# A change to a kernel

A Trainium2 kernel in raw Bass. Each change is traced through the code before it is run; then its result is given, and at the end why.

## The inputs

From the reference program:

~~~python
kernel_name = 'mk_seq_postln_d2_jaxref_r4_19a700'
~~~

The reference program's inputs, by name, type and shape:

~~~text
L0_attn_x: float32 [4, 2048, 256]
L0_attn_Wqkvg: float32 [1024, 256]
L0_attn_bqkvg: float32 [1024]
L0_attn_wave_frequency: float32 [16]
L0_attn_wave_damping: float32 [16]
L0_attn_wave_phase: float32 [16]
L0_attn_field_coupling: float32 [16, 16]
L0_attn_Wout: float32 [256, 256]
L0_attn_bout: float32 [256]
L0_ffn_sim_matrix: float32 [256, 16]
L0_ffn_gates: float32 [16]
L0_ffn_q_proj: float32 [16, 256, 64]
L0_ffn_k_proj: float32 [16, 256, 64]
L0_ffn_v_proj: float32 [16, 256, 64]
L0_ffn_o_proj: float32 [16, 64, 256]
L1_attn_W_in: float32 [256, 1024]
L1_attn_conv_w: float32 [512, 1, 4]
L1_attn_conv_b: float32 [512]
L1_attn_W_x: float32 [512, 32]
L1_attn_W_dt: float32 [512, 512]
L1_attn_b_dt: float32 [512]
L1_attn_A_log: float32 [16]
L1_attn_D: float32 [512]
L1_attn_W_out: float32 [512, 256]
L1_ffn_router_indices: int32 [512, 2]
L1_ffn_routing_weights: float32 [512, 8]
L1_ffn_gate_up_proj: float32 [8, 256, 512]
L1_ffn_gate_up_proj_bias: float32 [8, 512]
L1_ffn_down_proj: float32 [8, 256, 256]
L1_ffn_down_proj_bias: float32 [8, 256]
~~~

## The kernel

This version passes the check below. Parts that the changes do not touch are left out, as marked.

~~~python
import math
from contextlib import ExitStack
import concourse.bass as bass
from concourse import mybir
F32 = mybir.dt.float32
BF16 = mybir.dt.bfloat16
I32 = mybir.dt.int32
ALU = mybir.AluOpType
ACT = mybir.ActivationFunctionType
AX = mybir.AxisListType
P = 128
BATCH, SEQ, D = 4, 2048, 256
# ... lines 13 to 19 left out
EXPERTS, EHD = 16, 64
# ... lines 21 to 27 left out
def build_program(nc, t, out):
# ... lines 29 to 32 left out
    with top:
# ... lines 34 to 51 left out
        def layer_norm(name, s, tok, xT=None, tiles=TILES, tr_bank=6):
# ... lines 53 to 59 left out
            class Steps:
# ... lines 61 to 79 left out
                def scale(dve, g):
                    dve.wait_ge(rstd_ready, g + 1)
                    for i in range(4 * g, 4 * g + 4):
                        last = dve.tensor_scalar(tok[:, i, :], tok[:, i, :], mv[:, i, 0:1], rstd[:, i:i + 1],
                                                 ALU.subtract, ALU.mult)
                    last.then_inc(norm_done, 1)
# ... lines 86 to 118 left out
def layer0(nc, t, out, top, tile, sem, sems, clear, bank, ident, ones, half_pow, layer_norm, kpad, x2_dram,
           x2T_dram):
    with ExitStack() as L:
# ... lines 122 to 134 left out
        with ExitStack() as s:
# ... lines 136 to 154 left out
            with nc.Block() as block:
# ... lines 156 to 187 left out
                def _(act):
                    act.wait_ge(small, 16 * 7)
                    act.mul(bg_half[:, :], bq[:, 3 * KC:4 * KC], 0.5)
                    act.activation(gate_sig[:, :], gts[:, :], ACT.Tanh, scale=0.5)
                    act.activation(sm[:, 0:1], damp[:, :], ACT.Abs).then_inc(a1, 1)
                    act.wait_ge(a1, 1)
                    act.activation(sm[:, 1:2], sm[:, 0:1], ACT.Exp, scale=-1.0).then_inc(a1, 1)
# ... lines 195 to 197 left out
                    act.activation(decay[:, :], tf[:, :], ACT.Exp, scale=sm[:, 3:4]).then_inc(a1, 1)
# ... lines 199 to 293 left out
def wave_branch(nc, t, b, s, tile, sem, bank, ident, tok, xT, wqkvg, bq, bg_half, bout, wout, toep, cct, dpad,
# ... lines 295 to 305 left out
    with nc.Block() as block:
# ... lines 307 to 333 left out
        def _(act):
            for u, (c, n) in enumerate(units):
# ... lines 336 to 344 left out
                act.activation(tmp[:, w, 4, :], g, ACT.Tanh, bias=bg_half[:, c:c + 1], scale=0.5)\
# ... lines 346 to 374 left out
    with nc.Block() as block:
# ... lines 376 to 421 left out
        def _(dve):
# ... lines 423 to 435 left out
            for g in range(TILES // 4):
# ... lines 437 to 440 left out
                if g:
                    ln1.scale(dve, g - 1)
            ln1.scale(dve, TILES // 4 - 1)
def head_mixture(nc, b, s, tile, sem, bank, ident, half_pow, tok, xT, wmoh, wo, simn, gate_sig, causal,
# ... lines 445 to 583 left out
    with ExitStack() as g:
# ... lines 585 to 587 left out
        scale = 1.0 / math.sqrt(EHD)
# ... lines 589 to 596 left out
        with nc.Block() as block:
# ... lines 598 to 632 left out
            def _(dve):
                def maximum(i):
# ... lines 635 to 640 left out
                    dve.tensor_scalar(mx[:, i:i + 1], mx[:, i:i + 1], -scale, None, ALU.mult).then_inc(mr, 1)
# ... lines 642 to 657 left out
            def _(act):
                for i in range(TILES):
                    width = (i + 1) * P
                    act.wait_ge(mr, i + 1)
                    act.activation(prob[:, i % 2, 0:width], bank(0, 4)[:, 0:width], ACT.Exp, bias=mx[:, i:i + 1],
                                   scale=scale, accum_out=den[:, i:i + 1]).then_inc(pr, 1)
    with ExitStack() as g:
# ... lines 665 to 669 left out
        with nc.Block() as block:
# ... lines 671 to 713 left out
            def _(dve):
# ... lines 715 to 724 left out
                for i in range(TILES):
# ... lines 726 to 729 left out
                    if i and i % 4 == 0:
                        ln2.statistics(dve, i // 4 - 1)
                        if i > 4:
                            ln2.scale(dve, i // 4 - 2)
                add(TILES - 1)
                ln2.statistics(dve, TILES // 4 - 1)
                ln2.scale(dve, TILES // 4 - 2)
                ln2.scale(dve, TILES // 4 - 1)
# ... lines 738 to 807 left out
def state_space(nc, b, s, tile, sem, bank, ident, tok, w_in, w_dt, w_x, w_out, cw, cb, bdt, dskip, a_neg, pick, bc3,
# ... lines 809 to 811 left out
    with ExitStack() as g:
# ... lines 813 to 818 left out
        with nc.Block() as block:
# ... lines 820 to 844 left out
            def _(act):
# ... lines 846 to 850 left out
                for m in range(KI):
# ... lines 852 to 854 left out
                    act.activation(xc[:, m % 2, :], bank(4 * (m % 2), 4), ACT.Identity,
                                   bias=cb[:, m:m + 1], scale=cw[:, m, TAPS - 1:TAPS])
# ... lines 857 to 938 left out
    with ExitStack() as g:
# ... lines 940 to 953 left out
        with nc.Block() as block:
# ... lines 955 to 999 left out
            def _(act):
                for d in range(2):
                    act.sem_inc(sv[d], 1)
                for g_, (pair, half) in enumerate(rounds):
                    o = g_ * N
                    def decay(n, d):
                        act.activation(da[:, d, :], dt[:, 2 * pair + d, half * HALF:(half + 1) * HALF], ACT.Exp,
                                       scale=a_neg[:, bass.ds(n, 1)]).then_inc(ar[d], 1)
# ... lines 1008 to 1037 left out
            @block.vector
            def _(dve):
                for g_, (pair, half) in enumerate(rounds):
                    o = g_ * N
                    at = slice(half * HALF, (half + 1) * HALF)
                    def spread_u(now, d):
                        dve.wait_ge(br, now)
                        return dve.tensor_tensor(bb[:, d, :], dtu[:, 2 * pair + d, at], bank(BS, 2), ALU.mult)
                    def scan(n, now, d):
                        dve.wait_ge(ar[d], now)
                        dve.wait_ge(sv[d], now)
                        dve.wait_ge(bd[d], now)
                        dve.wait_ge(hr[d], now)
                        first = 0.0 if half == 0 else state[:, 2 * pair + d, bass.ds(n, 1)]
                        dve.tensor_tensor_scan(h[:, d, :], da[:, d, :], bb[:, d, :], first, ALU.mult, ALU.add)\
                           .then_inc(sd[d], 1)
                    def product(now):
                        dve.wait_ge(cc, now)
                        dve.wait_ge(yr[0], now)
                        dve.wait_ge(sd[0], now)
                        dve.tensor_tensor(hc[:, 0, :], h[:, 0, :], bank(CS, 2), ALU.mult).then_inc(hr[0], 1)
                    spread_u(o + 1, 1).then_inc(bd[1], 1)
                    spread_u(o + 1, 0).then_inc(bd[0], 1)
                    with dve.Fori(0, N - 1) as n:
                        now = dve.snap(n + (o + 1))
                        after = dve.snap(n + (o + 2))
                        scan(n, now, 1)
                        scan(n, now, 0)
                        dve.wait_ge(sd[1], now)
                        spread_u(after, 1).then_inc(bd[1], 1)
                        product(now)
                        spread_u(after, 0).then_inc(bd[0], 1)
                    scan(N - 1, o + N, 1)
                    scan(N - 1, o + N, 0)
                    product(o + N)
                    dve.wait_ge(yz, g_ + 1)
                    for d in range(2):
                        m = 2 * pair + d
                        op = dve.scalar_tensor_tensor(dt[:, m, at], u[:, m, at], dskip[:, m:m + 1],
                                                      bank(Y + 2 * d, 2), ALU.mult, ALU.add)
                    op.then_inc(yd, 1)
    with ExitStack() as g:
        th = tile(g, "thz", [P, 2, 2, CHUNK])
        pr, tr, zu, mm, su, kp, st = (sem(n) for n in ("z_proj", "z_tanh", "z_used", "out_mm", "out_used",
                                                       "tokens_kept", "out_stored"))
        ln3 = layer_norm("ln3", g, tok)
        ln4 = layer_norm("ln4", g, tok)
        units = [(n, h) for n in range(CHUNKS) for h in range(KI // 2)]
        with nc.Block() as block:
            @block.tensor
            def _(pe):
                def project(n):
                    pe.wait_ge(zu, 2 * n + 2)
                    for i in range(4 * n, 4 * n + 4):
                        if i >= 2:
                            pe.wait_ge(su, i - 1)
                        for k in range(KI):
                            last = pe.matmul(bank(6 + i % 2)[:, 0:D], dt[:, k, i * P:(i + 1) * P], w_out[:, k, :],
                                             start=(k == 0), stop=(k == KI - 1))
                        last.then_inc(mm, 1)
                for u, (n, h) in enumerate(units):
                    if u >= 3:
                        pe.wait_ge(zu, u - 2)
                    for j in range(2):
                        m = 2 * h + j
                        for k in range(KC):
                            last = pe.matmul(bank(2 * (u % 3) + j), w_in[:, k, INNER + m * P:INNER + (m + 1) * P],
                                             xT[:, k, n * CHUNK:(n + 1) * CHUNK], start=(k == 0), stop=(k == KC - 1))
                    last.then_inc(pr, 1)
                    if n and h:
                        project(n - 1)
                project(CHUNKS - 1)
            @block.scalar
            def _(act):
                def keep():
                    act.wait_ge(ln3.done, 1)
                    act.activation(kept[:, :, :], tok[:, 0:MOE_TOK // P, :], ACT.Copy).then_inc(kp, 1)
                for u in range(len(units)):
                    act.wait_ge(pr, u + 1)
                    if u >= 2:
# ... lines 1118 to 1124 stand in the diff
                for g in range(TILES // 4):
                    ln3.root(pool, g)
                    if g:
                        ln4.root(pool, g - 1)
                ln4.root(pool, TILES // 4 - 1)
            @block.vector
            def _(dve):
                def gate(u):
                    n, h = units[u]
                    at = slice(n * CHUNK, (n + 1) * CHUNK)
                    dve.wait_ge(tr, u + 1)
                    dve.scalar_tensor_tensor(th[:, u % 2, :, :], th[:, u % 2, :, :], 1.0,
                                             bank(2 * (u % 3), 2).rearrange("p (j n) -> p j n", j=2),
                                             ALU.add, ALU.mult)
                    dve.drain()
                    dve.tensor_tensor(dt[:, 2 * h:2 * h + 2, at], dt[:, 2 * h:2 * h + 2, at], th[:, u % 2, :, :],
                                      ALU.mult).then_inc(zu, 1)
                def second_statistics(g):
                    if g == 0:
                        dve.wait_ge(kp, 1)
                    ln4.statistics(dve, g)
                gate(0)
                gate(1)
                for g in range(TILES // 4):
                    if g + 1 < CHUNKS:
                        gate(2 * g + 2)
                        gate(2 * g + 3)
                    for i in range(4 * g, 4 * g + 4):
# ... lines 1153 to 1168 stand in the diff
                for g in range(TILES // 4):
                    sp.wait_ge(ln4.done, g + 1)
                    sp.dma_start(out[b][4 * g * P:4 * (g + 1) * P, :].rearrange("(i p) d -> p i d", p=P),
                                 tok[:, 4 * g:4 * g + 4, :]).then_inc(st, 16)
                sp.wait_ge(st, 16 * TILES // 4)
def experts(nc, t, out, s, tile, sem, bank, ident, ones, tok, layer_norm):
    MT = MOE_TOK // P
    st = sem("moe_out_stored")
    ln5 = layer_norm("ln5", s, tok, tiles=MT)
    gup = tile(s, "gup", [P, KC, MOE_E, 2, MOE_F])
    down = tile(s, "down", [P, MOE_F // P, MOE_E, D])
    gub = tile(s, "gub", [P, MOE_E, 2, KC])
    db = tile(s, "db", [1, MOE_E, D])
    two = tile(s, "two", [1, P])
    ri = tile(s, "ri", [P, MT, 2], I32)
    rif = tile(s, "rif", [P, MT, 2])
    rwt = tile(s, "rwt", [P, MT, MOE_E])
    cnt = tile(s, "cnt", [P, MT, MOE_E])
    x3T = tile(s, "x3T", [P, KC, MOE_TOK])
    gate = tile(s, "gate", [P, 2, KC, MOE_TOK])
    up = tile(s, "up", [P, 2, KC, MOE_TOK])
    th = tile(s, "moe_th", [P, 2, KC, MOE_TOK])
    inter = tile(s, "inter", [P, 2, KC, MOE_TOK])
    ld, tr, tc = sem("moe_loaded"), sem("x3_tr"), sem("x3_copied")
    gr, gm, gt, iu, ir, dr, du, rt = (sem(n) for n in (
        "gu_ready", "gate_clipped", "gate_tanh", "gu_used", "inter_ready", "down_ready", "down_used", "route_ready"))
    with nc.Block() as block:
        @block.sync
        def _(sp):
            for k in range(KC):
                rows = slice(k * P, (k + 1) * P)
                sp.dma_start(gup[:, k, :, :, :].rearrange("p e g f -> p e (g f)"),
                             t["gate_up"][:, rows, :].rearrange("e p n -> p e n")).then_inc(ld, 16)
                sp.dma_start(down[:, k, :, :], t["down"][:, rows, :].rearrange("e p n -> p e n")).then_inc(ld, 16)
            with nc.allow_non_contiguous_dma(reason="biases, once"):
                sp.dma_start(gub[:, :, :, :].rearrange("p e g k -> p (e g k)"),
                             t["gate_up_bias"].rearrange("(x p) -> p x", p=P)).then_inc(ld, 16)
            sp.dma_start(db[:, :, :], t["down_bias"].rearrange("(o e) d -> o e d", o=1)).then_inc(ld, 16)
            sp.dma_start(ri[:, :, :], t["router_indices"].rearrange("(i p) k -> p i k", p=P)).then_inc(ld, 16)
            sp.dma_start(rwt[:, :, :], t["routing_weights"].rearrange("(i p) e -> p i e", p=P)).then_inc(ld, 16)
            sp.wait_ge(ln5.done, 1)
            sp.dma_start(out[0, 0:MOE_TOK, :].rearrange("(i p) d -> p i d", p=P), tok[:, 0:MT, :]).then_inc(st, 16)
            sp.wait_ge(st, 16)
        @block.gpsimd
        def _(pool):
            pool.memset(two[:, :], 2.0).then_inc(sem("two_ready"), 1)
            ln5.root(pool, 0)
        @block.tensor
        def _(pe):
            for k in range(KC):
                for i in range(MT):
                    last = pe.transpose(bank(k)[:, i * P:(i + 1) * P], tok[:, i, k * P:(k + 1) * P], ident[:, :])
            last.then_inc(tr, 1)
            pe.wait_ge(tc, 1)
            pe.wait_ge(ld, 16 * 8)
            pe.wait_ge(sem("two_ready"), 1)
            def down_proj(e):
                pe.wait_ge(ir, e + 1)
                for i in range(MT):
                    if e >= 1:
                        pe.wait_ge(du, MT * (e - 1) + i + 1)
                    o = bank(4 + i)[:, 0:D]
                    for k in range(KC):
                        pe.matmul(o, inter[:, e % 2, k, i * P:(i + 1) * P], down[:, k, e, :], start=(k == 0),
                                  stop=False)
                    pe.matmul(o, two[:, :], db[:, e, :], start=False, stop=True).then_inc(dr, 1)
            for e in range(MOE_E):
                if e >= 1:
                    pe.wait_ge(iu, e)
                for g in range(2):
                    for m in range(KC):
                        for k in range(KC):
                            last = pe.matmul(bank(2 * g + m), gup[:, k, e, g, m * P:(m + 1) * P], x3T[:, k, :],
                                             start=(k == 0), stop=(k == KC - 1))
                last.then_inc(gr, 1)
                if e:
                    down_proj(e - 1)
            down_proj(MOE_E - 1)
        @block.scalar
        def _(act):
            act.wait_ge(tr, 1)
            act.activation(x3T[:, :, :], bank(0, 2).rearrange("p (k n) -> p k n", k=KC), ACT.Copy).then_inc(tc, 1)
            for e in range(MOE_E):
                act.wait_ge(gm, e + 1)
                act.activation(th[:, e % 2, :, :], gate[:, e % 2, :, :], ACT.Tanh, scale=ALPHA / 2).then_inc(gt, 1)
        @block.vector
        def _(dve):
# ... lines 1256 to 1296 left out
            ln5.scale(dve, 0)
# ... lines 1298 to 1348 left out
~~~

## The check

Each version is built for the chip and then run in the instruction-level simulator with its race detector on. The run must end, and the outputs must be finite and agree with the reference within bounds. A version can fail by a data race, a semaphore race, a deadlock, NaN or inf, wrong values, a read of memory that it has not written, or a refusal by the build. The simulator fills memory that was never written with NaN and refuses most reads of bytes that still belong to an earlier tile. The race detector takes semaphore waits and drains, with what follows from them, as order. Queue order serves between TensorE's matmuls and transposes, except in the row-tile case below; on another engine it does not order a compute instruction's write after an earlier compute instruction's read, whatever the distance. It also counts as data races, when nothing orders them, two engines on one PSUM bank and 32-partition quadrant, reads included; two matmuls from different row tiles of one tiling mode into one bank and quadrant; and two Pool instructions in which different Q7 cores both read or both write the same 16 partitions, the cores being counted from each operand's start partition. A wait on an engine's compute instruction covers its earlier compute instructions. Most reads of SBUF or PSUM bytes last written under another tensor's name are refused, padding included.

## Change 1, to the kernel above

~~~diff
--- before.py
+++ after.py
@@ -1118,7 +1118,7 @@
                         act.wait_ge(zu, u - 1)
                     act.activation(th[:, u % 2, :, :], bank(2 * (u % 3), 2).rearrange("p (j n) -> p j n", j=2),
                                    ACT.Tanh, scale=0.5).then_inc(tr, 1)
-                    if u == 5:
+                    if u == 3:
                         keep()
             @block.gpsimd
             def _(pool):
@@ -1153,16 +1153,17 @@
                         dve.wait_ge(mm, i + 1)
                         dve.tensor_tensor(tok[:, i, :], tok[:, i, :], bank(6 + i % 2)[:, 0:D], ALU.add)\
                            .then_inc(su, 1)
+                        if g and i % 4 == 0:
+                            ln3.scale(dve, g - 1)
+                        if g and i % 4 == 1:
+                            second_statistics(g - 1)
+                        if g > 1 and i % 4 == 2:
+                            ln4.scale(dve, g - 2)
                     ln3.statistics(dve, g)
-                    if g:
-                        ln3.scale(dve, g - 1)
-                        second_statistics(g - 1)
-                        if g > 1:
-                            ln4.scale(dve, g - 2)
                 last = TILES // 4 - 1
+                ln4.scale(dve, last - 1)
                 ln3.scale(dve, last)
                 second_statistics(last)
-                ln4.scale(dve, last - 1)
                 ln4.scale(dve, last)
             @block.sync
             def _(sp):
~~~

### Trace

1. The diff, in order.
- Hunk 1, scalar queue: `if u == 5:` becomes `if u == 3:`. `keep()` (waits `ln3.done`, reads `tok`, writes `kept`, increments `kp`) moves ahead of the Tanh of units 4 and 5.
- Hunk 2a, vector queue: `ln3.scale(dve, g - 1)`, `second_statistics(g - 1)` and `ln4.scale(dve, g - 2)` move from after `ln3.statistics(dve, g)` into the token loop, at `i % 4` equal to 0, 1 and 2. They touch `tok` and the statistics tiles.
- Hunk 2b, tail: `ln4.scale(dve, last - 1)` moves ahead of `ln3.scale(dve, last)`.
- No tile, bank, shape or semaphore is new.

2. Sizes. `project(n)` waits `pe.wait_ge(zu, 2 * n + 2)` and covers tokens `4 * n` to `4 * n + 3`, so each chunk has two units and four token tiles of 128. That makes a chunk 512 columns, with 4 chunks, 8 units and TILES = 16. `units` runs (0,0), (0,1), (1,0), and so on.

3. Hunk 1: what satisfies `act.wait_ge(ln3.done, 1)` in `keep()`? The printed `scale` ends with `last.then_inc(norm_done, 1)`. The line binding `done` is left out, but the store loop does `sp.wait_ge(ln4.done, g + 1)` before sending `tok` tiles of group g to `out`. That use needs a count of finished `scale` calls. So `ln3.done` reaches 1 only when `ln3.scale(dve, 0)` completes on the vector engine.

4. Vector queue by hand, in the changed version.
- `gate(0)`, `gate(1)`: wait `tr` 1 and 2.
- g = 0: `if g + 1 < CHUNKS` holds, so `gate(2)` and `gate(3)` wait `tr` 3 and 4. Adds for i = 0..3 wait `mm` 1..4. All three moved conditions require `g`, so none fires. Then `ln3.statistics(dve, 0)`.
- g = 1: `gate(4)` first, with `dve.wait_ge(tr, 5)`; `gate(5)` with `tr` 6; then the add for i = 4 with `mm` 5; only then `ln3.scale(dve, 0)`.

5. Scalar queue by hand. u = 0..3 each wait `pr` and, from u = 2, `zu` at u - 1, and raise `tr` to 1, 2, 3, 4. After u = 3, `keep()` is issued and waits `ln3.done >= 1`. The Tanh for u = 4, which would raise `tr` to 5, stands behind it on this queue. The Trainium skill's PSUM page describes the ScalarE queue as strict FIFO, so the later Tanh cannot pass the waiting one.

6. Do these two waits close a cycle? Vector is held at `dve.wait_ge(tr, 5)` in `gate(4)`, ahead of `ln3.scale(dve, 0)`. Scalar is held at `ln3.done >= 1`, ahead of the fifth `tr` increment. No other instruction in this block increments `tr`, and the only call of `ln3.scale(dve, 0)` is the one at g = 1, i = 4. Neither can move, whatever the tensor engine and Pool do.

7. Comparison with `u == 5`: there `tr` reaches 6 before `keep()` blocks, so `gate(4)` and `gate(5)` clear and the vector engine reaches `ln3.scale(dve, 0)`. That placement is the earliest that works with these gates; u = 3 is two units too soon.

8. Do the other parties reach the same stall rather than failing earlier? `project(0)` is issued after unit 3 and waits `zu` 2, which `gate(1)` supplies; its four matmul groups wait `su` 1 and 2 from i = 2 on, which the adds supply. g = 0 finishes. `ln3.root(pool, 0)` can run. Thus the block advances to `gate(4)` and stops there in the first batch.

9. Hunk 2a, apart from the stall: can `ln4.scale` at g = 2, i = 10 starve on Pool's order? It needs `ln4.root(pool, 0)`, which follows `ln3.root(pool, 1)`; both statistics were issued in g = 1 or earlier on the vector queue. At g = 3, i = 14, `ln4.root(pool, 1)` follows `ln3.root(pool, 2)`, fed at the end of g = 2. Both are met.

10. Hunk 2b: `ln4.scale(dve, 2)` needs `ln4.root(pool, 2)`, behind `ln3.root(pool, 3)`, whose input is `ln3.statistics(dve, 3)`, issued just before the tail. It is met. The waits inside `statistics` and `root` are left out, so their memory ordering is not judged here.

11. Weighing. The reordering of the norms shows no circular wait of its own. The move of `keep()` gives a two-engine cycle, scalar on `ln3.done` and vector on `tr` 5, independent of timing. The forecast is a deadlock in the output block of `state_space`.

Verdict before the run: it deadlocks (chance of passing: 2 in 100).

### Result

The version deadlocked.

~~~text
DeadlockException: Deadlock detected!
simulate(): machine quiescent with 49 timeline(s) still parked — deadlock:
  core 0 I-4675: parked on SemWait { wait: SyncWait { sync_type: semaphore, id: 206, ant_name: Some("out_used"), wait_mode: sem_ge_imm, wait_value: Some(5), wait_reg: None }, receive_overhead_ns: 29 }
  core 0 I-4749: parked on SemWait { wait: SyncWait { sync_type: semaphore, id: 211, ant_name: Some("ln3_norm_done"), wait_mode: sem_ge_imm, wait_value: Some(1), wait_reg: None }, receive_overhead_ns: 8 }
  core 0 I-4767: parked on SemWait { wait: SyncWait { sync_type: semaphore, id: 209, ant_name: Some("ln3_var_ready"), wait_mode: sem_ge_imm, wait_value: Some(2), wait_reg: None }, receive_overhead_ns: 35 }
[cut]
~~~

## Trying a fix

Steps 4 to 6 found it: `ln3_norm_done` 1 (I-4749) is `keep()`'s wait. `out_used` 5 and `ln3_var_ready` 2 merely follow; the list is cut. A repair must raise `tr` to 6 before `keep()`; u == 4 would still starve `gate(5)`, so that line returns to 5.

~~~diff
--- before.py
+++ after.py
@@ -1119,5 +1119,5 @@
                     act.activation(th[:, u % 2, :, :], bank(2 * (u % 3), 2).rearrange("p (j n) -> p j n", j=2),
                                    ACT.Tanh, scale=0.5).then_inc(tr, 1)
-                    if u == 3:
+                    if u == 5:
                         keep()
             @block.gpsimd
~~~

With `tr` at 6, `gate(4)` and `gate(5)` clear, `project(1)` supplies `mm` 5, and `ln3.scale(dve, 0)` at i = 4 releases `keep()`. Its `kp` then releases `second_statistics(0)` at i = 5, and units 6 and 7 follow. The moved norm calls stay. The risk is a race they hide in the left-out body of `statistics`; the `rstd_ready` wait in `scale` likely keeps the chain ordered, so a pass is expected. Chance of passing: 88 in 100.

The patched version passed the check.

The run confirms that `if u == 5:` cures the deadlock with hunk 2 in place; the patched version was not run on a chip. It takes hunk 1 back, so Tanh 4 and 5 again precede `keep()`. "A repair must raise `tr` to 6" is too strong: `ln3.scale(dve, 0)` ahead of `gate(4)` is another place to mend, untested. The forecast's order through `rstd_ready` rests partly on left-out lines.

## Why change 1 failed

A queue that issues in order cannot reach an increment that stands behind its own unsatisfied wait. The rule comes from the code's waits and the Trainium skill's PSUM page, which gives ScalarE and VectorE strict FIFO queues. Before the change, the Tanh of units 4 and 5 stood ahead of `keep()`, so both gates had their counts. The cycle depends on no timing, so a chip would hang too (not run).

The trace in hindsight. The forecast of a deadlock was right. Step 6 decided it, by joining the scalar wait of step 5 to the vector order of step 4. Step 7 recounts correctly for the printed gate order: at u == 4 only five `tr` increments would precede `keep()`, and `gate(5)` needs 6. Step 3 inferred `ln3.done` from the store loop because its binding is left out; the semaphore name in the message supports the inference. Steps 9 and 10 left the memory order inside `statistics` and `root` open; the patched version keeps the moved norm calls and passes, so the check accepts them together, though no run tested one alone. Step 9 did not treat `kp`: in the patched version `second_statistics(0)` follows `ln3.scale(dve, 0)`, which releases `keep()`.

To carry over. When a waiting call moves earlier on an in-order engine queue, list the increments now behind it and check whether the engine expected to release it must first receive one of them, directly or through other engines.
